# A change to a kernel

A Trainium2 kernel in raw Bass. Each change is traced through the code before it is run; then its result is given, and at the end why.

## The inputs

From the reference program:

~~~python
kernel_name = 'mk_xattn_ffn_d1_seqx_r4_6b7252'
~~~

The reference program's inputs, by name, type and shape:

~~~text
x: float32 [2, 512, 1024]
ctx_4096: float32 [2, 1024, 1024]
L0_xattn_x1_scale: float32 [1]
L0_xattn_x1_zp: float32 [1]
L0_xattn_x2_scale: float32 [1]
L0_xattn_x2_zp: float32 [1]
L0_ffn_gate_w: float32 [8, 1024]
L0_ffn_base_w: float32 [1024, 1024]
L0_ffn_base_b: float32 [1024]
L0_ffn_lora_A: float32 [8, 16, 1024]
L0_ffn_lora_B: float32 [8, 1024, 16]
~~~

## The kernel

This version passes the check below. Parts that the changes do not touch are left out, as marked.

~~~python
from contextlib import ExitStack
import concourse.bass as bass
from concourse import mybir
F32 = mybir.dt.float32
F32R = mybir.dt.float32r
F16 = mybir.dt.float16
I16 = mybir.dt.int16
U16 = mybir.dt.uint16
U32 = mybir.dt.uint32
ALU = mybir.AluOpType
ACT = mybir.ActivationFunctionType
P = 128
HALF = 512
CENTRE = 128.0
QMAX = 255.0
EPS = 1e-5
SCALING = 2.0
RING = 4
QSLOTS = 3
POOL_SCALED = (2, 5)
ACT_X = (1, 2, 3)
WARM_UP = 20
def xattn_ffn(nc, x, ctx, scales, w_t, ag_t, b_t, base_b, out):
    NB, S, D = x.shape
    S2 = ctx.shape[1]
    TILES = NB * S // P
    TPB = S // P
    KT = D // P
    CT = S2 // P
    AG = ag_t.shape[1] // KT
    ER = b_t.shape[0]
    E = AG - ER
    R = ER // E
# ... lines 34 to 38 left out
    place = [(nc.sbuf_base + 63) // 64 * 64]
    def sb(name, shape, dt, at=None):
        size = mybir.dt.size(dt)
        for n in shape[1:]:
            size *= n
        where = place[0] if at is None else at
        if at is None:
            place[0] += (size + 31) // 32 * 32
        return nc.alloc_sbuf_tensor_at(name, shape, dt, offset=where)
    with ExitStack() as stack:
        def psum(name, shape, dt=F32):
            return stack.enter_context(nc.psum_tensor(name, shape, dt))
        def sem(name):
            return stack.enter_context(nc.semaphore(name))
        x_sb = sb("x_sb", [P, TILES, D], F32)
# ... lines 54 to 77 left out
        ones = sb("ones", [P, P], F16)
# ... lines 79 to 82 left out
        q_in = sb("q_in", [P, 4], F32)
        q_rec = sb("q_rec", [P, 4], F32)
# ... lines 85 to 89 left out
        mv = sb("mv", [P, 2, TILES, 2], F32)
        r0 = sb("r0", [P, 2, TILES], F32)
        r_v = sb("r_v", [P, 2, TILES], F32)
        r_h = sb("r_h", [P, 2, TILES], F32)
        rstd = sb("rstd", [P, 2, TILES], F32)
        qa = sb("qa", [P, TILES], F32)
        qn = sb("qn", [P, TILES], F32)
        qb = sb("qb", [P, TILES], F32)
        rowsum = sb("rowsum", [P, TILES], F32)
        rowfix = sb("rowfix", [P, TILES], F32)
        low_g = sb("low_g", [P, AG], F32)
        top = sb("top", [P, 8], F32)
        top_i = sb("top_i", [P, 8], U32)
        ex = sb("ex", [P, 1], F32)
        den = sb("den", [P, 1], F32)
# ... lines 105 to 111 left out
        ps_g = psum("ps_g", [P, HALF])
        ffn_bank = [ps_odd, ps_even]
        def att_bank(t):
            return ps_odd if t == 1 else ps_even if t == 2 else ps_att
        def y_bank(t, g):
            return ps_g if (t, g) == (0, 1) else ps_t
        ps_th = ps_t[:, :].bitcast(F16)
        low_t = ps_g[:, HALF - P:HALF]
        x0_rest = sem("x0_rest")
        x_in = [sem(f"x_in{t}") for t in range(TILES)]
        spare_in = [sem(f"spare_in{k}") for k in range(TPB)]
        ring_in = [sem(f"ring_in{r}") for r in range(RING)]
        w_in = [sem(f"w_in{k}") for k in range(KT)]
        ag_in = sem("ag_in")
        b_in = sem("b_in")
        q_loaded = sem("q_loaded")
        stored = sem("stored")
        consts = sem("consts")
        q_ready = sem("q_ready")
        ss_ready = sem("ss_ready")
        dve_step = sem("dve_step")
        pool_step = sem("pool_step")
        var_ready = [sem(f"var_ready{i}") for i in range(2)]
        logv_ready = [sem(f"logv_ready{i}") for i in range(2)]
        r0_ready = [sem(f"r0_ready{i}") for i in range(2)]
        qb_ready = sem("qb_ready")
        qx_ready = [sem(f"qx_ready{t}") for t in range(TILES)]
        c1_ready = sem("c1_ready")
        c1t_psum = sem("c1t_psum")
        c1t_in = {t: sem(f"c1t_in{t}") for t in range(TPB, TILES)}
        c1t_ready = sem("c1t_ready")
        rowsum_ready = sem("rowsum_ready")
        rowfix_ready = sem("rowfix_ready")
# ... lines 145 to 154 left out
        y_ready = sem("y_ready")
        bias_added = [sem(f"bias_added{t}") for t in range(TILES)]
        yt_psum = sem("yt_psum")
# ... lines 158 to 177 left out
        def context_raw(k):
            return x_sb[:, TPB + k, :] if k < TPB else ring[:, k % RING, :]
        def context_landed(eng, k):
            if k < TPB:
                eng.wait_ge(spare_in[k], 16)
            else:
                eng.wait_ge(ring_in[k % RING], 16 * (k // RING))
        def context_scaled(eng, k):
            if k in POOL_SCALED:
                eng.wait_ge(cpool_ready, POOL_SCALED.index(k) + 1)
            else:
                eng.wait_ge(cact_ready, act_scaled.index(k) + 1)
        def rows_of(part, t, k):
            return yt[:, t % 2, part, k, :]
        block = stack.enter_context(nc.Block())
        @block.sync
        def _(sp):
            def load_x(t):
                if t >= TPB:
                    context_scaled(sp, t - TPB)
                if t == 0:
                    for h in range(2):
                        cols = slice(h * HALF, (h + 1) * HALF)
                        sp.dma_start(x_sb[:, 0, cols], x_d[0][:, cols]).then_inc(x_in[0] if h == 0 else x0_rest, 16)
                    return
                if t == TPB:
                    for i in range(2, TPB):
                        sp.wait_ge(zfix_added[i], 16)
                if t == 1:
                    sp.wait_ge(consts, 4 + E)
                sp.dma_start(x_sb[:, t, :], x_d[t]).then_inc(x_in[t], 16)
            def load_context(k):
                if k == 1:
                    sp.wait_ge(consts, 4 + E)
                if k < TPB:
                    sp.dma_start(context_raw(k), ctx_d[k]).then_inc(spare_in[k], 16)
                    return
                if k >= 2 * RING:
                    context_scaled(sp, k - RING)
                sp.dma_start(context_raw(k), ctx_d[k]).then_inc(ring_in[k % RING], 16)
            def transpose_c1(t):
                sp.wait_ge(c1_ready, t + 1)
                sp.wait_ge(att_done, t - 3)
                sp.dma_start(c1t[:, t % 4], c1[:, t % 4, :], transpose=True).then_inc(c1t_in[t], 16)
            def load_ag():
                sp.dma_start(ag_raw[:, :], ag_t).then_inc(ag_in, 16)
            def load_w(k):
                sp.dma_start(w_raw[:, k, :], w_d[k]).then_inc(w_in[k], 16)
            def load_b():
                sp.dma_start(b_raw[:, :], b_t).then_inc(b_in, 16)
            def store(t, h):
                cols = slice(h * HALF, (h + 1) * HALF)
                sp.wait_ge(out_ready, 2 * t + h + 1)
                sp.dma_start(out_d[t][:, cols], x_sb[:, t, cols]).then_inc(stored, 16)
            load_x(0)
            for k in range(0, 2):
                load_x(k + 1)
                load_context(k)
            for k in range(2, 7):
                load_context(k)
            load_x(3)
            load_context(7)
            load_context(8)
            load_b()
            load_w(0)
            load_ag()
            for k in range(1, 8):
                load_w(k)
            load_x(4)
            for k in range(9, 15):
                load_context(k)
            for k in range(5, 8):
                load_x(k)
            load_context(15)
            store(0, 0)
# ... lines 253 to 273 left out
        def _(pool):
            steps = [0]
            def chain(ins):
                steps[0] += 1
                ins.then_inc(pool_step, 1)
                pool.wait_ge(pool_step, steps[0])
            pool.memset(eps[:, :], EPS).then_inc(consts, 1)
            chain(pool.memset(ident_f[:, :], 0.0))
            pool.affine_select(out=ident_f[:, :], in_=ident_f[:, :], compare_op=ALU.not_equal, fill=1.0, base=0,
                               pattern=[[-1, P]], channel_multiplier=1).then_inc(consts, 1)
            pool.wait_ge(consts, 2)
            pool.tensor_copy(ident_h[:, :], ident_f[:, :]).then_inc(consts, 1)
            pool.memset(ones[:, :], 1.0).then_inc(consts, 1)
            for e in range(E):
                pool.memset(iota[:, e:e + 1], float(e)).then_inc(consts, 1)
            def scale_context(k):
                pool.wait_ge(q_ready, 1)
                context_landed(pool, k)
                if k >= QSLOTS:
                    pool.wait_ge(c2_ready, k - QSLOTS + 1)
                pool.tensor_scalar(qc[:, k % QSLOTS, :], context_raw(k), q_rec[:, 2:3], q_in[:, 3:4],
                                   ALU.mult, ALU.add).then_inc(cpool_ready, 1)
            def add_zfix(t):
                pool.wait_ge(zfix_ready, 2 * (t // TPB) + 2)
                pool.wait_ge(qx_ready[t], 1)
                pool.dma_start(x_sb[:, t, :], zfix[:, :], accum_op=ALU.add).then_inc(zfix_added[t], 16)
            def add_bias(t):
                pool.wait_ge(y_ready, t + 1)
                pool.dma_start(x_sb[:, t, :], base_b.rearrange("(a d) -> a d", a=1).broadcast_to([P, D]),
                               accum_op=ALU.add).then_inc(bias_added[t], 16)
            for k in POOL_SCALED:
                scale_context(k)
            add_zfix(2)
            add_zfix(3)
            for t in range(TPB - 1):
                add_bias(t)
            for t in range(TPB, TILES):
                add_zfix(t)
                add_bias(t - 1)
            add_bias(TILES - 1)
        @block.scalar
        def _(act):
            def first_guess(ln, t):
                act.wait_ge(var_ready[ln], t + 1)
                act.activation(ln_v[:, ln, t:t + 1], mv[:, ln, t, 1:2], ACT.Ln,
                               bias=eps[:, :]).then_inc(logv_ready[ln], 1)
                act.wait_ge(logv_ready[ln], t + 1)
                act.activation(r0[:, ln, t:t + 1], ln_v[:, ln, t:t + 1], ACT.Exp,
                               scale=-0.5).then_inc(r0_ready[ln], 1)
            def scale_context(k):
                act.wait_ge(q_ready, 1)
                context_landed(act, k)
                if k >= QSLOTS:
                    act.wait_ge(c2_ready, k - QSLOTS + 1)
                act.activation(qc[:, k % QSLOTS, :], context_raw(k), ACT.Relu, bias=q_in[:, 3:4],
                               scale=q_rec[:, 2:3]).then_inc(cact_ready, 1)
            def scale_x(t):
                act.wait_ge(qb_ready, t + 1)
                if t >= 2:
                    act.wait_ge(c1_ready, t - 1)
                act.activation(qx[:, t % 2, :], x_sb[:, t, :], ACT.Relu, bias=qb[:, t:t + 1],
                               scale=qa[:, t:t + 1]).then_inc(qx_ready[t], 1)
            def take_c1t(t):
                act.wait_ge(c1t_psum, t + 1)
                act.activation(c1t[:, t].rearrange("p k m -> p (k m)"), ps_th, ACT.Copy,
                               bias=-CENTRE if t == 0 else 0.0).then_inc(c1t_ready, 1)
            def zero_point_row(t):
                act.wait_ge(c1_ready, t + 1)
                act.activation(junk[:, :], c1[:, t % 4, :], ACT.Copy, bias=-CENTRE if t == 0 else 0.0,
                               accum_out=rowsum[:, t:t + 1]).then_inc(rowsum_ready, 1)
                if t == 0:
                    act.wait_ge(ss_ready, 1)
                act.wait_ge(rowsum_ready, t + 1)
                act.mul(rowfix[:, t:t + 1], rowsum[:, t:t + 1], ssd2).then_inc(rowfix_ready, 1)
            def zero_point_columns(b):
                act.wait_ge(colsum_psum, b + 1)
                if b == 0:
                    act.wait_ge(ss_ready, 1)
                else:
                    act.wait_ge(x1_first, 2)
                    for t in range(2, TPB):
                        act.wait_ge(zfix_added[t], 16)
                for h in range(2):
                    act.activation(zfix[:, h * HALF:(h + 1) * HALF], ps_even[h][:, :], ACT.Identity, bias=ssdd,
                                   scale=ssd1).then_inc(zfix_ready, 1)
            def split_w_hi(k):
                act.wait_ge(w_in[k], 16)
                act.activation(w_hi[:, k, :], w_raw[:, k, :], ACT.Copy).then_inc(whi_ready, 1)
            def split_b_hi():
                act.wait_ge(b_in, 16)
                act.activation(b_hi[:, :], b_raw[:, :], ACT.Copy).then_inc(bhi_ready, 1)
            def split_ag_hi():
                act.wait_ge(ag_in, 16)
                act.activation(ag[:, :, 0, :], ag_raw[:, :].rearrange("p (k n) -> p k n", k=KT),
                               ACT.Copy).then_inc(ag_hi_ready, 1)
            def split_y_hi(t, g):
                act.wait_ge(yt_psum, 2 * t + g + 1)
                if t >= 2:
                    act.wait_ge(ffn_done, t - 1)
                if t == 1:
                    act.wait_ge(ag_ready, 1)
                act.activation(yt[:, t % 2, 0, 4 * g:4 * g + 4, :].rearrange("p k m -> p (k m)"), y_bank(t, g)[:, :],
                               ACT.Copy).then_inc(yhi_ready, 1)
            def exp_gate(t):
                act.wait_ge(top_ready, t + 1)
                act.activation(ex[:, :], top[:, 0:1], ACT.Exp, bias=top[:, 1:2], scale=-1.0).then_inc(ex_ready, 1)
            def split_low_hi(t):
                act.wait_ge(lowt_psum, t + 1)
                if t >= 1:
                    act.wait_ge(ffn_done, t)
                act.activation(lt_hi[:, :], low_t, ACT.Copy).then_inc(lthi_ready, 1)
            act.dma_start(q_in[:, :], scales.rearrange("(a b) -> a b", a=1).broadcast_to([P, 4])).then_inc(q_loaded, 16)
            act.preload_act_table_set("natural_log_exp_and_others")
            act.wait_ge(consts, 1)
            first_guess(0, 0)
            first_guess(0, 1)
# ... lines 390 to 400 left out
            scale_x(2)
            zero_point_columns(0)
            scale_x(3)
            take_c1t(2)
            take_c1t(3)
            first_guess(1, 0)
            split_w_hi(0)
            split_ag_hi()
            split_b_hi()
            split_y_hi(0, 0)
            split_w_hi(1)
            split_y_hi(0, 1)
            split_w_hi(2)
            first_guess(1, 1)
            for k in range(3, 6):
                split_w_hi(k)
            split_y_hi(1, 0)
            split_w_hi(6)
            split_w_hi(7)
            split_y_hi(1, 1)
            first_guess(1, 2)
            scale_context(8)
            exp_gate(0)
            scale_context(9)
            zero_point_row(0)
            split_low_hi(0)
            exp_gate(1)
            zero_point_row(1)
# ... lines 429 to 432 left out
            scale_context(11)
            split_low_hi(1)
            scale_x(4)
            scale_context(12)
            scale_context(13)
            first_guess(1, 3)
            exp_gate(2)
            scale_context(14)
            scale_context(15)
            zero_point_row(2)
            split_y_hi(3, 0)
            split_low_hi(2)
            zero_point_row(3)
# ... lines 446 to 448 left out
            first_guess(0, 7)
            split_y_hi(3, 1)
            scale_x(5)
            exp_gate(3)
            split_low_hi(3)
            first_guess(1, 4)
            scale_x(7)
            split_y_hi(4, 0)
            scale_x(6)
            split_y_hi(4, 1)
            first_guess(1, 5)
            zero_point_row(4)
            zero_point_row(5)
            split_y_hi(5, 0)
            exp_gate(4)
            split_low_hi(4)
            split_y_hi(5, 1)
            first_guess(1, 6)
            split_y_hi(6, 0)
            zero_point_row(6)
            split_y_hi(6, 1)
            exp_gate(5)
            split_low_hi(5)
            first_guess(1, 7)
            exp_gate(6)
            split_y_hi(7, 0)
            split_low_hi(6)
            split_y_hi(7, 1)
            exp_gate(7)
            split_low_hi(7)
            zero_point_row(7)
        @block.vector
        def _(dve):
            steps = [0]
            def chain(ins):
                steps[0] += 1
                ins.then_inc(dve_step, 1)
                dve.wait_ge(dve_step, steps[0])
            def quant_reciprocals():
                dve.wait_ge(q_loaded, 16)
                chain(dve.reciprocal(q_rec[:, :], q_in[:, :]))
                dve.tensor_scalar(q_d[:, :], q_in[:, :], -1.0, CENTRE, ALU.mult, ALU.add).then_inc(q_ready, 1)
            def quant_constants():
                dve.wait_ge(q_ready, 1)
                chain(dve.tensor_scalar(ss, q_in[:, 0:1], q_in[:, 2:3], None, ALU.mult))
                chain(dve.tensor_scalar(ssd1, ss, q_d[:, 1:2], None, ALU.mult))
                chain(dve.tensor_scalar(ssd2, ss, q_d[:, 3:4], None, ALU.mult))
                dve.tensor_scalar(ssdd, ssd1, q_d[:, 3:4], float(S2), ALU.mult, ALU.mult).then_inc(ss_ready, 1)
            def variance(ln, t):
                if ln == 0:
                    dve.wait_ge(x_in[t], 16)
                elif t < 2:
                    dve.wait_ge(x1_first, t + 1)
                else:
                    dve.wait_ge(att_taken, 2 * t + 2)
                dve.bn_stats(stats[:, ln, t, 0, :], x_sb[:, t, 0:HALF]).then_inc(dve_step, 1)
                steps[0] += 1
                if ln == 0 and t == 0:
                    dve.wait_ge(x0_rest, 16)
                chain(dve.bn_stats(stats[:, ln, t, 1, :], x_sb[:, t, HALF:D]))
                dve.bn_aggr(mv[:, ln, t, :], stats[:, ln, t, :, :].rearrange("p a b -> p (a b)")).then_inc(var_ready[ln], 1)
            def sharpen(ln, t):
                g = r0[:, ln, t:t + 1]
                dve.wait_ge(r0_ready[ln], t + 1)
                chain(dve.tensor_scalar(r_v[:, ln, t:t + 1], mv[:, ln, t, 1:2], EPS, g, ALU.add, ALU.mult))
                chain(dve.tensor_scalar(r_h[:, ln, t:t + 1], r_v[:, ln, t:t + 1], g, -0.5, ALU.mult, ALU.mult))
                chain(dve.tensor_scalar(rstd[:, ln, t:t + 1], r_h[:, ln, t:t + 1], 1.5, g, ALU.add, ALU.mult))
            def x_constants(t):
                sharpen(0, t)
                if t == 0:
                    dve.wait_ge(q_ready, 1)
                if t == 0:
                    chain(dve.tensor_scalar(qa[:, t:t + 1], rstd[:, 0, t:t + 1], q_rec[:, 0:1], None, ALU.mult))
                    dve.tensor_scalar(qb[:, t:t + 1], mv[:, 0, t, 0:1], qa[:, t:t + 1], q_in[:, 1:2],
                                      ALU.mult, ALU.subtract).then_inc(qb_ready, 1)
                    return
                chain(dve.tensor_scalar(qn[:, t:t + 1], rstd[:, 0, t:t + 1], q_rec[:, 0:1], -1.0, ALU.mult, ALU.mult))
                dve.tensor_scalar(qa[:, t:t + 1], rstd[:, 0, t:t + 1], q_rec[:, 0:1], None,
                                  ALU.mult).then_inc(dve_step, 1)
                steps[0] += 1
                dve.tensor_scalar(qb[:, t:t + 1], mv[:, 0, t, 0:1], qn[:, t:t + 1], q_in[:, 1:2],
                                  ALU.mult, ALU.add).then_inc(qb_ready, 1)
            def scale_first_x():
                dve.wait_ge(qb_ready, 1)
                dve.wait_ge(dve_step, steps[0])
                dve.tensor_scalar(qx[:, 0, :], x_sb[:, 0, :], qa[:, 0:1], qb[:, 0:1],
                                  ALU.mult, ALU.subtract).then_inc(qx_ready[0], 1)
            def cut_x(t):
                dve.wait_ge(qx_ready[t], 1)
                if t >= 4:
                    dve.wait_ge(c1t_psum, t - 3)
                    dve.wait_ge(rowsum_ready, t - 3)
                if t == 0:
                    dve.tensor_scalar(c1[:, 0, :], qx[:, 0, :], 0.0, QMAX, ALU.max, ALU.min).then_inc(c1_ready, 1)
                else:
                    dve.tensor_scalar(c1[:, t % 4, :], qx[:, t % 2, :], QMAX, -CENTRE,
                                      ALU.min, ALU.add).then_inc(c1_ready, 1)
            def cut_context(k):
                context_scaled(dve, k)
                if k >= CT:
                    dve.wait_ge(att_done, TPB)
                    dve.wait_ge(colsum_psum, 1)
                dve.tensor_scalar(c2[:, k % CT, :], qc[:, k % QSLOTS, :], QMAX, -CENTRE,
                                  ALU.min, ALU.add).then_inc(c2_ready, 1)
            def add_attention(t):
                dve.wait_ge(att_done, t + 1)
                if t == 0:
                    dve.wait_ge(ss_ready, 1)
                elif t > 1:
                    dve.wait_ge(zfix_added[t], 16)
                for h in range(2):
                    cols = slice(h * HALF, (h + 1) * HALF)
                    dve.scalar_tensor_tensor(out=x_sb[:, t, cols], in0=att_bank(t)[h][:, :], scalar=ss,
                                             in1=x_sb[:, t, cols], op0=ALU.mult, op1=ALU.add).then_inc(att_taken, 1)
            def add_zfix(t):
                dve.wait_ge(zfix_ready, 2)
                dve.wait_ge(att_taken, 2 * t + 2)
                dve.tensor_tensor(x_sb[:, t, :], x_sb[:, t, :], zfix[:, :], ALU.add).then_inc(x1_first, 1)
            def sum_context(k):
                a = c2[:, 0, :] if k == 1 else csum[:, :]
                if k > 1:
                    dve.wait_ge(csum_ready, k - 1)
                dve.wait_ge(c2_ready, CT + k + 1)
                dve.tensor_tensor(csum[:, :], a, c2[:, k, :], ALU.add).then_inc(csum_ready, 1)
            def normalise_x1(t):
                sharpen(1, t)
                if t >= 1:
                    dve.wait_ge(yt_psum, 2 * t)
                dve.tensor_scalar(y[:, :], x_sb[:, t, :], mv[:, 1, t, 0:1], rstd[:, 1, t:t + 1],
                                  ALU.subtract, ALU.mult).then_inc(y_ready, 1)
            def split_y_lo(t, g):
                dve.wait_ge(yhi_ready, 2 * t + g + 1)
                ks = slice(4 * g, 4 * g + 4)
                dve.tensor_tensor(yt[:, t % 2, 1, ks, :].rearrange("p k m -> p (k m)"), y_bank(t, g)[:, :],
                                  yt[:, t % 2, 0, ks, :].rearrange("p k m -> p (k m)").bitcast(F32),
                                  ALU.subtract).then_inc(ylo_ready, 1)
            def split_w_lo(k):
                dve.wait_ge(whi_ready, k + 1)
                dve.tensor_tensor(w_lo[:, k, :], w_raw[:, k, :], w_hi[:, k, :].bitcast(F32),
                                  ALU.subtract).then_inc(wlo_ready, 1)
            def split_b_lo():
                dve.wait_ge(bhi_ready, 1)
                dve.tensor_tensor(b_lo[:, :], b_raw[:, :], b_hi[:, :].bitcast(F32),
                                  ALU.subtract).then_inc(blo_ready, 1)
            def split_ag_lo():
                dve.wait_ge(ag_hi_ready, 1)
                dve.tensor_tensor(ag[:, :, 1, :], ag_raw[:, :].rearrange("p (k n) -> p k n", k=KT),
                                  ag[:, :, 0, :].bitcast(F32), ALU.subtract).then_inc(ag_ready, 1)
            def top_logits(t):
                dve.wait_ge(ag_done, t + 1)
                if t >= 1:
                    dve.wait_ge(loww_ready, t)
                chain(dve.tensor_copy(low_g[:, :], ps_g[:, 0:AG]))
                chain(dve.tensor_tensor(low_g[:, :], low_g[:, :], ps_g[:, AG:2 * AG], ALU.add))
                dve.max(top[:, :], low_g[:, ER:AG]).then_inc(top_ready, 1)
            def weigh_low(t):
                dve.wait_ge(top_ready, t + 1)
                chain(dve.max_index(top_i[:, :], top[:, :], low_g[:, ER:AG]))
                dve.wait_ge(ex_ready, t + 1)
                chain(dve.tensor_scalar(den[:, :], ex[:, :], 1.0, 1.0 / SCALING, ALU.add, ALU.mult))
                dve.reciprocal(w0[:, :], den[:, :]).then_inc(dve_step, 1)
                steps[0] += 1
                chain(dve.scalar_tensor_tensor(out=hot[:, 0, :], in0=iota[:, :], scalar=top_i[:, 1:2],
                                               in1=ex[:, :].broadcast_to([P, E]), op0=ALU.is_equal, op1=ALU.mult))
                chain(dve.scalar_tensor_tensor(out=hot[:, 1, :], in0=iota[:, :], scalar=top_i[:, 0:1],
                                               in1=hot[:, 0, :], op0=ALU.is_equal, op1=ALU.add))
                if t >= 1:
                    dve.wait_ge(lowt_psum, t)
                dve.scalar_tensor_tensor(out=low_w[:, :].rearrange("p (e r) -> p e r", e=E),
                                         in0=low_g[:, 0:ER].rearrange("p (e r) -> p e r", e=E), scalar=w0[:, :],
                                         in1=hot[:, 1, :].unsqueeze(2).broadcast_to([P, E, R]),
                                         op0=ALU.mult, op1=ALU.mult).then_inc(loww_ready, 1)
            def split_low_lo(t):
                dve.wait_ge(lthi_ready, t + 1)
                dve.tensor_tensor(lt_lo[:, :], low_t, lt_hi[:, :].bitcast(F32), ALU.subtract).then_inc(ltlo_ready, 1)
            def finish_tile(t):
                dve.wait_ge(bias_added[t], 16)
                dve.wait_ge(rowfix_ready, t + 1)
                for h in range(2):
                    dve.wait_ge(ffn_done if h else ffn_half, t + 1)
                    cols = slice(h * HALF, (h + 1) * HALF)
                    dve.scalar_tensor_tensor(out=x_sb[:, t, cols], in0=ffn_bank[t % 2][h][:, :],
                                             scalar=rowfix[:, t:t + 1], in1=x_sb[:, t, cols],
                                             op0=ALU.add, op1=ALU.add).then_inc(out_ready, 1)
            quant_reciprocals()
            variance(0, 0)
            quant_constants()
            x_constants(0)
            variance(0, 1)
            scale_first_x()
            cut_x(0)
            variance(0, 2)
            cut_context(0)
            x_constants(1)
            cut_context(1)
            cut_x(1)
            cut_context(2)
            x_constants(2)
            for k in range(3, 6):
                cut_context(k)
            variance(0, 3)
            cut_context(6)
            cut_context(7)
            x_constants(3)
            cut_x(2)
            add_attention(0)
            add_zfix(0)
            cut_x(3)
            variance(1, 0)
            add_attention(1)
            normalise_x1(0)
            add_zfix(1)
            variance(1, 1)
            split_y_lo(0, 0)
            split_ag_lo()
            split_y_lo(0, 1)
            normalise_x1(1)
            split_w_lo(0)
            split_b_lo()
            split_w_lo(1)
            add_attention(2)
            split_y_lo(1, 0)
            variance(1, 2)
            top_logits(0)
            split_w_lo(2)
            split_w_lo(3)
            split_y_lo(1, 1)
            normalise_x1(2)
            weigh_low(0)
            top_logits(1)
            for k in range(4, 8):
                split_w_lo(k)
            split_low_lo(0)
            weigh_low(1)
            variance(0, 4)
            finish_tile(0)
            split_y_lo(2, 0)
            x_constants(4)
            cut_context(8)
            cut_context(9)
            sum_context(1)
            cut_context(10)
            split_y_lo(2, 1)
            sum_context(2)
# ... lines 693 to 698 left out
            cut_context(12)
            top_logits(2)
            sum_context(4)
            weigh_low(2)
            cut_context(13)
            cut_context(14)
            normalise_x1(3)
            cut_context(15)
            finish_tile(1)
            sum_context(5)
            sum_context(6)
            split_y_lo(3, 0)
            sum_context(7)
            split_low_lo(2)
            variance(0, 5)
            variance(0, 6)
            variance(0, 7)
            x_constants(5)
            x_constants(6)
            split_y_lo(3, 1)
            top_logits(3)
            cut_x(5)
            weigh_low(3)
            add_attention(4)
            variance(1, 4)
            x_constants(7)
            normalise_x1(4)
            finish_tile(2)
            split_y_lo(4, 0)
            split_low_lo(3)
            add_attention(5)
            cut_x(6)
            split_y_lo(4, 1)
            variance(1, 5)
            cut_x(7)
            finish_tile(3)
            normalise_x1(5)
            top_logits(4)
            weigh_low(4)
            split_y_lo(5, 0)
            split_y_lo(5, 1)
            split_low_lo(4)
            add_attention(6)
            variance(1, 6)
            normalise_x1(6)
            split_y_lo(6, 0)
            split_y_lo(6, 1)
            finish_tile(4)
            top_logits(5)
            weigh_low(5)
            add_attention(7)
            split_low_lo(5)
            variance(1, 7)
            normalise_x1(7)
            top_logits(6)
            weigh_low(6)
            finish_tile(5)
            split_y_lo(7, 0)
            split_low_lo(6)
            split_y_lo(7, 1)
# ... lines 759 to 764 left out
        def _(pe):
            t_bank_free = [None]
            def wait_t_bank():
                if t_bank_free[0] is not None:
                    pe.wait_ge(*t_bank_free[0])
            def warm_up():
                for _i in range(WARM_UP):
                    pe.matmul(ps_g[:, :], ones[:, :], ones[:, :].unsqueeze(1).broadcast_to([P, HALF // P, P]),
                              start=True, stop=True)
            def keep_warm(n):
                for _i in range(n):
                    pe.matmul(ps_g[:, :], ones[:, :], ones[:, :].unsqueeze(1).broadcast_to([P, HALF // P, P]),
                              start=True, stop=True)
            def transpose_c1(t):
                wait_t_bank()
                pe.wait_ge(c1_ready, t + 1)
                for k in range(KT):
                    ins = pe.transpose(ps_th[:, k * P:(k + 1) * P], c1[:, t % 4, k * P:(k + 1) * P], ident_h[:, :])
                ins.then_inc(c1t_psum, 1)
                t_bank_free[0] = (c1t_ready, t + 1)
            def transpose_y(t, g):
                if y_bank(t, g) is ps_t:
                    wait_t_bank()
                pe.wait_ge(y_ready, t + 1)
                for k in range(4 * g, 4 * g + 4):
                    ins = pe.transpose(y_bank(t, g)[:, (k % 4) * P:(k % 4 + 1) * P], y[:, k * P:(k + 1) * P], ident_f[:, :])
                ins.then_inc(yt_psum, 1)
                if y_bank(t, g) is ps_t:
                    t_bank_free[0] = (ylo_ready, 2 * t + g + 1)
            def attention(t, k):
                pe.wait_ge(c2_ready, CT * (t // TPB) + k + 1)
                if k == 0:
                    if t < TPB:
                        pe.wait_ge(c1t_ready, t + 1)
                    else:
                        pe.wait_ge(c1t_in[t], 16)
                    if t == 2:
                        pe.wait_ge(zfix_ready, 2)
                    if t == 3:
                        pe.wait_ge(att_taken, 2)
                    if t >= TPB:
                        pe.wait_ge(att_taken, 2 * t)
                for h in range(2):
                    ins = pe.matmul(att_bank(t)[h][:, :], c1t[:, t % 4, k, :], c2[:, k, h * HALF:(h + 1) * HALF],
                                    start=(k == 0), stop=(k == CT - 1))
                if k == CT - 1:
                    ins.then_inc(att_done, 1)
            def column_sums_first(k):
                pe.wait_ge(c2_ready, k + 1)
                for h in range(2):
                    ins = pe.matmul(ps_even[h][:, :], ones[:, :], c2[:, k, h * HALF:(h + 1) * HALF],
                                    start=(k == 0), stop=(k == CT - 1))
                if k == CT - 1:
                    ins.then_inc(colsum_psum, 1)
            def column_sums_second():
                pe.wait_ge(csum_ready, CT - 1)
                pe.wait_ge(out_ready, 4)
                for h in range(2):
                    ins = pe.matmul(ps_even[h][:, :], ones[:, :], csum[:, h * HALF:(h + 1) * HALF],
                                    start=True, stop=True)
                ins.then_inc(colsum_psum, 1)
# ... lines 826 to 844 left out
            def bank_free(t):
                if t == 0:
                    pe.wait_ge(att_taken, 4)
                elif t == 1:
                    pe.wait_ge(att_taken, 6)
                else:
                    pe.wait_ge(out_ready, 2 * (t - 1))
                    if t == 3:
                        pe.wait_ge(zfix_ready, 4)
            def one_pass(t, k, part, w, halves, start):
                for h in halves:
                    pe.matmul(ffn_bank[t % 2][h][:, :], rows_of(part, t, k), w[:, k, h * HALF:(h + 1) * HALF],
                              start=start, stop=False)
            def base_high(t, k):
                if k == 0:
                    bank_free(t)
                if k % 4 == 0:
                    pe.wait_ge(ylo_ready, 2 * t + k // 4 + 1)
                pe.wait_ge(whi_ready, k + 1)
                one_pass(t, k, 0, w_hi, (0, 1), k == 0)
                one_pass(t, k, 1, w_hi, (0, 1), False)
            def base_low(t, k):
                pe.wait_ge(wlo_ready, k + 1)
                one_pass(t, k, 0, w_lo, (0, 1), False)
            def base(t, k, halves=(0, 1)):
                if k == 0:
                    bank_free(t)
                if k % 4 == 0:
                    pe.wait_ge(ylo_ready, 2 * t + k // 4 + 1)
                one_pass(t, k, 0, w_hi, halves, k == 0)
                one_pass(t, k, 0, w_lo, halves, False)
                one_pass(t, k, 1, w_hi, halves, False)
            def transpose_low(t):
                pe.wait_ge(loww_ready, t + 1)
                if t == 0:
                    pe.wait_ge(top_ready, 2)
                else:
                    pe.wait_ge(ltlo_ready, t)
                pe.transpose(low_t, low_w[:, :], ident_f[:, :]).then_inc(lowt_psum, 1)
            def lora(t, h):
                if h == 0:
                    pe.wait_ge(ltlo_ready, t + 1)
                    if t == 0:
                        pe.wait_ge(blo_ready, 1)
                cols = slice(h * HALF, (h + 1) * HALF)
                bank = ffn_bank[t % 2][h][:, :]
                pe.matmul(bank, lt_hi[:, :], b_hi[:, cols], start=False, stop=False)
                pe.matmul(bank, lt_hi[:, :], b_lo[:, cols], start=False, stop=False)
                ins = pe.matmul(bank, lt_lo[:, :], b_hi[:, cols], start=False, stop=True)
                ins.then_inc(ffn_done if h else ffn_half, 1)
            pe.wait_ge(consts, 4)
            warm_up()
            keep_warm(14)
            transpose_c1(0)
            keep_warm(10)
            column_sums_first(0)
            column_sums_first(1)
            attention(0, 0)
            transpose_c1(1)
            attention(0, 1)
            attention(0, 2)
# ... lines 906 to 1062 left out
_SCALES = ("L0_xattn_x1_scale", "L0_xattn_x1_zp", "L0_xattn_x2_scale", "L0_xattn_x2_zp")
def kernel(**inputs):
# ... lines 1065 to 1082 left out
    aps = {name: nc.dram_tensor(name, a.shape, _mybir.dt.from_np(a.dtype), kind="ExternalInput").ap()
           for name, a in laid.items()}
    out = nc.dram_tensor("out_x", x.shape, _mybir.dt.float32, kind="ExternalOutput").ap()
# ... lines 1086 to 1090 left out
~~~

## The check

Each version is built for the chip and then run in the instruction-level simulator with its race detector on. The run must end, and the outputs must be finite and agree with the reference within bounds. A version can fail by a data race, a semaphore race, a deadlock, NaN or inf, wrong values, a read of memory that it has not written, or a refusal by the build. The simulator fills memory that was never written with NaN and refuses most reads of bytes that still belong to an earlier tile.

## Change 1, to the kernel above

~~~diff
--- before.py
+++ after.py
@@ -19,7 +19,10 @@
 QSLOTS = 3
 POOL_SCALED = (2, 5)
 ACT_X = (1, 2, 3)
-WARM_UP = 20
+WARM_UP = 16
+BEHIND_X = {2: ("x", 1), 3: ("x", 2)}
+BEHIND_CONTEXT = {1: ("x", 0), 2: ("c", 0), 3: ("c", 1), 4: ("c", 2), 5: ("c", 3), 6: ("c", 4), 7: ("x", 3)}
+BEHIND_W = {0: ("c", 6), 1: ("c", 7), 2: ("w", 0), 3: ("w", 1), 4: ("w", 2), 5: ("w", 3), 6: ("w", 4), 7: ("w", 5)}
 def xattn_ffn(nc, x, ctx, scales, w_t, ag_t, b_t, base_b, out):
     NB, S, D = x.shape
     S2 = ctx.shape[1]
@@ -95,6 +98,7 @@
         qa = sb("qa", [P, TILES], F32)
         qn = sb("qn", [P, TILES], F32)
         qb = sb("qb", [P, TILES], F32)
+        nmr = sb("nmr", [P, TILES], F32)
         rowsum = sb("rowsum", [P, TILES], F32)
         rowfix = sb("rowfix", [P, TILES], F32)
         low_g = sb("low_g", [P, AG], F32)
@@ -134,7 +138,9 @@
         var_ready = [sem(f"var_ready{i}") for i in range(2)]
         logv_ready = [sem(f"logv_ready{i}") for i in range(2)]
         r0_ready = [sem(f"r0_ready{i}") for i in range(2)]
+        qb_first = sem("qb_first")
         qb_ready = sem("qb_ready")
+        norm_ready = sem("norm_ready")
         qx_ready = [sem(f"qx_ready{t}") for t in range(TILES)]
         c1_ready = sem("c1_ready")
         c1t_psum = sem("c1t_psum")
@@ -192,6 +198,13 @@
         block = stack.enter_context(nc.Block())
         @block.sync
         def _(sp):
+            def landed(kind, n):
+                if kind == "x":
+                    sp.wait_ge(x_in[n] if n else x0_rest, 16)
+                elif kind == "c":
+                    context_landed(sp, n)
+                else:
+                    sp.wait_ge(w_in[n], 16)
             def load_x(t):
                 if t >= TPB:
                     context_scaled(sp, t - TPB)
@@ -203,12 +216,14 @@
                 if t == TPB:
                     for i in range(2, TPB):
                         sp.wait_ge(zfix_added[i], 16)
-                if t == 1:
-                    sp.wait_ge(consts, 4 + E)
+                if t in BEHIND_X:
+                    landed(*BEHIND_X[t])
                 sp.dma_start(x_sb[:, t, :], x_d[t]).then_inc(x_in[t], 16)
             def load_context(k):
-                if k == 1:
+                if k == 0:
                     sp.wait_ge(consts, 4 + E)
+                if k in BEHIND_CONTEXT:
+                    landed(*BEHIND_CONTEXT[k])
                 if k < TPB:
                     sp.dma_start(context_raw(k), ctx_d[k]).then_inc(spare_in[k], 16)
                     return
@@ -222,6 +237,7 @@
             def load_ag():
                 sp.dma_start(ag_raw[:, :], ag_t).then_inc(ag_in, 16)
             def load_w(k):
+                landed(*BEHIND_W[k])
                 sp.dma_start(w_raw[:, k, :], w_d[k]).then_inc(w_in[k], 16)
             def load_b():
                 sp.dma_start(b_raw[:, :], b_t).then_inc(b_in, 16)
@@ -230,19 +246,22 @@
                 sp.wait_ge(out_ready, 2 * t + h + 1)
                 sp.dma_start(out_d[t][:, cols], x_sb[:, t, cols]).then_inc(stored, 16)
             load_x(0)
-            for k in range(0, 2):
-                load_x(k + 1)
+            load_context(0)
+            load_x(1)
+            load_context(1)
+            load_context(2)
+            load_x(2)
+            load_context(3)
+            load_context(4)
+            load_x(3)
+            for k in range(5, CT):
                 load_context(k)
-            for k in range(2, 7):
-                load_context(k)
-            load_x(3)
-            load_context(7)
-            load_context(8)
-            load_b()
             load_w(0)
             load_ag()
-            for k in range(1, 8):
+            for k in range(1, KT):
                 load_w(k)
+            load_b()
+            load_context(8)
             load_x(4)
             for k in range(9, 15):
                 load_context(k)
@@ -293,22 +312,57 @@
                     pool.wait_ge(c2_ready, k - QSLOTS + 1)
                 pool.tensor_scalar(qc[:, k % QSLOTS, :], context_raw(k), q_rec[:, 2:3], q_in[:, 3:4],
                                    ALU.mult, ALU.add).then_inc(cpool_ready, 1)
+            def newton(ln, t):
+                g = r0[:, ln, t:t + 1]
+                pool.wait_ge(r0_ready[ln], t + 1)
+                chain(pool.tensor_scalar(r_v[:, ln, t:t + 1], mv[:, ln, t, 1:2], EPS, g, ALU.add, ALU.mult))
+                chain(pool.tensor_scalar(r_h[:, ln, t:t + 1], r_v[:, ln, t:t + 1], g, -0.5, ALU.mult, ALU.mult))
+                chain(pool.tensor_scalar(rstd[:, ln, t:t + 1], r_h[:, ln, t:t + 1], 1.5, g, ALU.add, ALU.mult))
+            def x_constants(t):
+                pool.wait_ge(q_ready, 1)
+                newton(0, t)
+                chain(pool.tensor_scalar(qn[:, t:t + 1], rstd[:, 0, t:t + 1], q_rec[:, 0:1], -1.0, ALU.mult, ALU.mult))
+                pool.tensor_scalar(qa[:, t:t + 1], rstd[:, 0, t:t + 1], q_rec[:, 0:1], None,
+                                   ALU.mult).then_inc(pool_step, 1)
+                steps[0] += 1
+                pool.tensor_scalar(qb[:, t:t + 1], mv[:, 0, t, 0:1], qn[:, t:t + 1], q_in[:, 1:2],
+                                   ALU.mult, ALU.add).then_inc(qb_ready, 1)
+                pool.wait_ge(pool_step, steps[0])
+            def y_constants(t):
+                newton(1, t)
+                pool.tensor_scalar(nmr[:, t:t + 1], mv[:, 1, t, 0:1], rstd[:, 1, t:t + 1], -1.0,
+                                   ALU.mult, ALU.mult).then_inc(norm_ready, 1)
             def add_zfix(t):
                 pool.wait_ge(zfix_ready, 2 * (t // TPB) + 2)
                 pool.wait_ge(qx_ready[t], 1)
                 pool.dma_start(x_sb[:, t, :], zfix[:, :], accum_op=ALU.add).then_inc(zfix_added[t], 16)
             def add_bias(t):
                 pool.wait_ge(y_ready, t + 1)
+                if t == 0:
+                    pool.wait_ge(b_in, 16)
                 pool.dma_start(x_sb[:, t, :], base_b.rearrange("(a d) -> a d", a=1).broadcast_to([P, D]),
                                accum_op=ALU.add).then_inc(bias_added[t], 16)
-            for k in POOL_SCALED:
-                scale_context(k)
+            x_constants(1)
+            scale_context(2)
+            x_constants(2)
+            scale_context(5)
+            x_constants(3)
             add_zfix(2)
             add_zfix(3)
-            for t in range(TPB - 1):
-                add_bias(t)
+            y_constants(0)
+            y_constants(1)
+            add_bias(0)
+            y_constants(2)
+            add_bias(1)
+            x_constants(4)
+            y_constants(3)
+            add_bias(2)
+            x_constants(5)
             for t in range(TPB, TILES):
+                if t < TPB + 2:
+                    x_constants(t + 2)
                 add_zfix(t)
+                y_constants(t)
                 add_bias(t - 1)
             add_bias(TILES - 1)
         @block.scalar
@@ -328,7 +382,7 @@
                 act.activation(qc[:, k % QSLOTS, :], context_raw(k), ACT.Relu, bias=q_in[:, 3:4],
                                scale=q_rec[:, 2:3]).then_inc(cact_ready, 1)
             def scale_x(t):
-                act.wait_ge(qb_ready, t + 1)
+                act.wait_ge(qb_ready, t)
                 if t >= 2:
                     act.wait_ge(c1_ready, t - 1)
                 act.activation(qx[:, t % 2, :], x_sb[:, t, :], ACT.Relu, bias=qb[:, t:t + 1],
@@ -366,6 +420,12 @@
                 act.wait_ge(ag_in, 16)
                 act.activation(ag[:, :, 0, :], ag_raw[:, :].rearrange("p (k n) -> p k n", k=KT),
                                ACT.Copy).then_inc(ag_hi_ready, 1)
+            def normalise_x1(t):
+                act.wait_ge(norm_ready, t + 1)
+                if t >= 1:
+                    act.wait_ge(yt_psum, 2 * t)
+                act.activation(y[:, :], x_sb[:, t, :], ACT.Identity, bias=nmr[:, t:t + 1],
+                               scale=rstd[:, 1, t:t + 1]).then_inc(y_ready, 1)
             def split_y_hi(t, g):
                 act.wait_ge(yt_psum, 2 * t + g + 1)
                 if t >= 2:
@@ -404,6 +464,7 @@
             take_c1t(2)
             take_c1t(3)
             first_guess(1, 0)
+            normalise_x1(0)
             split_w_hi(0)
             split_ag_hi()
             split_b_hi()
@@ -412,6 +473,7 @@
             split_y_hi(0, 1)
             split_w_hi(2)
             first_guess(1, 1)
+            normalise_x1(1)
             for k in range(3, 6):
                 split_w_hi(k)
             split_y_hi(1, 0)
@@ -419,6 +481,7 @@
             split_w_hi(7)
             split_y_hi(1, 1)
             first_guess(1, 2)
+            normalise_x1(2)
             scale_context(8)
             exp_gate(0)
             scale_context(9)
@@ -436,6 +499,7 @@
             scale_context(12)
             scale_context(13)
             first_guess(1, 3)
+            normalise_x1(3)
             exp_gate(2)
             scale_context(14)
             scale_context(15)
@@ -452,11 +516,13 @@
             exp_gate(3)
             split_low_hi(3)
             first_guess(1, 4)
+            normalise_x1(4)
             scale_x(7)
             split_y_hi(4, 0)
             scale_x(6)
             split_y_hi(4, 1)
             first_guess(1, 5)
+            normalise_x1(5)
             zero_point_row(4)
             zero_point_row(5)
             split_y_hi(5, 0)
@@ -464,12 +530,14 @@
             split_low_hi(4)
             split_y_hi(5, 1)
             first_guess(1, 6)
+            normalise_x1(6)
             split_y_hi(6, 0)
             zero_point_row(6)
             split_y_hi(6, 1)
             exp_gate(5)
             split_low_hi(5)
             first_guess(1, 7)
+            normalise_x1(7)
             exp_gate(6)
             split_y_hi(7, 0)
             split_low_hi(6)
@@ -507,29 +575,20 @@
                     dve.wait_ge(x0_rest, 16)
                 chain(dve.bn_stats(stats[:, ln, t, 1, :], x_sb[:, t, HALF:D]))
                 dve.bn_aggr(mv[:, ln, t, :], stats[:, ln, t, :, :].rearrange("p a b -> p (a b)")).then_inc(var_ready[ln], 1)
-            def sharpen(ln, t):
-                g = r0[:, ln, t:t + 1]
-                dve.wait_ge(r0_ready[ln], t + 1)
-                chain(dve.tensor_scalar(r_v[:, ln, t:t + 1], mv[:, ln, t, 1:2], EPS, g, ALU.add, ALU.mult))
-                chain(dve.tensor_scalar(r_h[:, ln, t:t + 1], r_v[:, ln, t:t + 1], g, -0.5, ALU.mult, ALU.mult))
-                chain(dve.tensor_scalar(rstd[:, ln, t:t + 1], r_h[:, ln, t:t + 1], 1.5, g, ALU.add, ALU.mult))
-            def x_constants(t):
-                sharpen(0, t)
-                if t == 0:
-                    dve.wait_ge(q_ready, 1)
-                if t == 0:
-                    chain(dve.tensor_scalar(qa[:, t:t + 1], rstd[:, 0, t:t + 1], q_rec[:, 0:1], None, ALU.mult))
-                    dve.tensor_scalar(qb[:, t:t + 1], mv[:, 0, t, 0:1], qa[:, t:t + 1], q_in[:, 1:2],
-                                      ALU.mult, ALU.subtract).then_inc(qb_ready, 1)
-                    return
-                chain(dve.tensor_scalar(qn[:, t:t + 1], rstd[:, 0, t:t + 1], q_rec[:, 0:1], -1.0, ALU.mult, ALU.mult))
-                dve.tensor_scalar(qa[:, t:t + 1], rstd[:, 0, t:t + 1], q_rec[:, 0:1], None,
-                                  ALU.mult).then_inc(dve_step, 1)
-                steps[0] += 1
-                dve.tensor_scalar(qb[:, t:t + 1], mv[:, 0, t, 0:1], qn[:, t:t + 1], q_in[:, 1:2],
-                                  ALU.mult, ALU.add).then_inc(qb_ready, 1)
+            def sharpen():
+                g = r0[:, 0, 0:1]
+                dve.wait_ge(r0_ready[0], 1)
+                chain(dve.tensor_scalar(r_v[:, 0, 0:1], mv[:, 0, 0, 1:2], EPS, g, ALU.add, ALU.mult))
+                chain(dve.tensor_scalar(r_h[:, 0, 0:1], r_v[:, 0, 0:1], g, -0.5, ALU.mult, ALU.mult))
+                chain(dve.tensor_scalar(rstd[:, 0, 0:1], r_h[:, 0, 0:1], 1.5, g, ALU.add, ALU.mult))
+            def first_x_constants():
+                sharpen()
+                dve.wait_ge(q_ready, 1)
+                chain(dve.tensor_scalar(qa[:, 0:1], rstd[:, 0, 0:1], q_rec[:, 0:1], None, ALU.mult))
+                dve.tensor_scalar(qb[:, 0:1], mv[:, 0, 0, 0:1], qa[:, 0:1], q_in[:, 1:2],
+                                  ALU.mult, ALU.subtract).then_inc(qb_first, 1)
             def scale_first_x():
-                dve.wait_ge(qb_ready, 1)
+                dve.wait_ge(qb_first, 1)
                 dve.wait_ge(dve_step, steps[0])
                 dve.tensor_scalar(qx[:, 0, :], x_sb[:, 0, :], qa[:, 0:1], qb[:, 0:1],
                                   ALU.mult, ALU.subtract).then_inc(qx_ready[0], 1)
@@ -570,12 +629,6 @@
                     dve.wait_ge(csum_ready, k - 1)
                 dve.wait_ge(c2_ready, CT + k + 1)
                 dve.tensor_tensor(csum[:, :], a, c2[:, k, :], ALU.add).then_inc(csum_ready, 1)
-            def normalise_x1(t):
-                sharpen(1, t)
-                if t >= 1:
-                    dve.wait_ge(yt_psum, 2 * t)
-                dve.tensor_scalar(y[:, :], x_sb[:, t, :], mv[:, 1, t, 0:1], rstd[:, 1, t:t + 1],
-                                  ALU.subtract, ALU.mult).then_inc(y_ready, 1)
             def split_y_lo(t, g):
                 dve.wait_ge(yhi_ready, 2 * t + g + 1)
                 ks = slice(4 * g, 4 * g + 4)
@@ -633,36 +686,31 @@
             quant_reciprocals()
             variance(0, 0)
             quant_constants()
-            x_constants(0)
+            first_x_constants()
             variance(0, 1)
             scale_first_x()
             cut_x(0)
             variance(0, 2)
             cut_context(0)
-            x_constants(1)
             cut_context(1)
             cut_x(1)
             cut_context(2)
-            x_constants(2)
             for k in range(3, 6):
                 cut_context(k)
             variance(0, 3)
             cut_context(6)
             cut_context(7)
-            x_constants(3)
             cut_x(2)
             add_attention(0)
             add_zfix(0)
             cut_x(3)
             variance(1, 0)
             add_attention(1)
-            normalise_x1(0)
             add_zfix(1)
             variance(1, 1)
             split_y_lo(0, 0)
             split_ag_lo()
             split_y_lo(0, 1)
-            normalise_x1(1)
             split_w_lo(0)
             split_b_lo()
             split_w_lo(1)
@@ -673,7 +721,6 @@
             split_w_lo(2)
             split_w_lo(3)
             split_y_lo(1, 1)
-            normalise_x1(2)
             weigh_low(0)
             top_logits(1)
             for k in range(4, 8):
@@ -683,7 +730,6 @@
             variance(0, 4)
             finish_tile(0)
             split_y_lo(2, 0)
-            x_constants(4)
             cut_context(8)
             cut_context(9)
             sum_context(1)
@@ -702,7 +748,6 @@
             weigh_low(2)
             cut_context(13)
             cut_context(14)
-            normalise_x1(3)
             cut_context(15)
             finish_tile(1)
             sum_context(5)
@@ -713,16 +758,12 @@
             variance(0, 5)
             variance(0, 6)
             variance(0, 7)
-            x_constants(5)
-            x_constants(6)
             split_y_lo(3, 1)
             top_logits(3)
             cut_x(5)
             weigh_low(3)
             add_attention(4)
             variance(1, 4)
-            x_constants(7)
-            normalise_x1(4)
             finish_tile(2)
             split_y_lo(4, 0)
             split_low_lo(3)
@@ -732,7 +773,6 @@
             variance(1, 5)
             cut_x(7)
             finish_tile(3)
-            normalise_x1(5)
             top_logits(4)
             weigh_low(4)
             split_y_lo(5, 0)
@@ -740,7 +780,6 @@
             split_low_lo(4)
             add_attention(6)
             variance(1, 6)
-            normalise_x1(6)
             split_y_lo(6, 0)
             split_y_lo(6, 1)
             finish_tile(4)
@@ -749,7 +788,6 @@
             add_attention(7)
             split_low_lo(5)
             variance(1, 7)
-            normalise_x1(7)
             top_logits(6)
             weigh_low(6)
             finish_tile(5)
@@ -769,10 +807,6 @@
                     pe.wait_ge(*t_bank_free[0])
             def warm_up():
                 for _i in range(WARM_UP):
-                    pe.matmul(ps_g[:, :], ones[:, :], ones[:, :].unsqueeze(1).broadcast_to([P, HALF // P, P]),
-                              start=True, stop=True)
-            def keep_warm(n):
-                for _i in range(n):
                     pe.matmul(ps_g[:, :], ones[:, :], ones[:, :].unsqueeze(1).broadcast_to([P, HALF // P, P]),
                               start=True, stop=True)
             def transpose_c1(t):
@@ -894,9 +928,7 @@
                 ins.then_inc(ffn_done if h else ffn_half, 1)
             pe.wait_ge(consts, 4)
             warm_up()
-            keep_warm(14)
             transpose_c1(0)
-            keep_warm(10)
             column_sums_first(0)
             column_sums_first(1)
             attention(0, 0)
~~~

### Trace

**Step 1. The hunks.**
- Constants: `WARM_UP` 20 to 16; tables `BEHIND_X`, `BEHIND_CONTEXT`, `BEHIND_W` added.
- `nmr` [P, 8] F32 added; semaphores `qb_first` and `norm_ready` added.
- SP: `landed` added; the `consts` waits move; loads are reordered; `load_b` and context 8 now follow the weights.
- Pool: `newton`, `x_constants(1..7)`, `y_constants(0..7)` added over `r_v`, `r_h`, `rstd`, `qn`, `qa`, `qb`, `nmr`; `add_bias(0)` also waits `b_in`.
- ACT: `scale_x` waits `qb_ready` at t instead of t + 1; `normalise_x1(0..7)` added, writing `y`.
- DVE: `x_constants`, `normalise_x1` and general `sharpen` go; `first_x_constants` remains for tile 0.
- PE: `keep_warm` and its two calls go; they wrote `ps_g`.

**Step 2. Sizes and SP loads.** Constants such as `load_x(4)` with `t == TPB` and weights 0 to 7 give TPB = 4, TILES = 8, CT = KT = 8. `nmr` takes 32 bytes a partition, and two semaphores are small beside the 256 on the core, of which some are reserved. Could a `landed` wait precede its own DMA? The order is x0, c0, x1, c1 (behind x0_rest), c2 (c0), x2 (x1), c3 (c1), c4 (c2), x3 (x2), c5 (c3), c6 (c4), c7 (x3). Each target was issued earlier. For c4, `context_landed` waits `ring_in[0]` at 16*(4//4) = 16, which is exactly that one DMA. Then w0 waits c6 (`ring_in[2]` 16), w1 waits c7, and w2 to w7 wait w0 to w5. None depends on compute other than Pool's constants, for which `load_context(0)` waits (`consts`). The next increment of `ring_in[2]` comes from c10, behind SP's own wait, so no other increment can meet it.

**Step 3. Late loads.** c8 waits `context_scaled(sp, 4)`, now after the weights and b. Could `load_b` being late close a loop? ACT `split_b_hi` and Pool `add_bias(0)` wait for it, but no load before b waits for either. `load_x(4)` waits `zfix_added[2]` and `[3]`; Pool issues those before any `y_constants` or `add_bias`. Whether `w_raw` shares bytes with another buffer is in lines left out. x1 still follows `consts, 4 + E`, because `load_context(0)` waits for it first on the same queue.

**Step 4. `qb_ready` counting.** Tile 0 now increments `qb_first`; Pool increments `qb_ready` for tiles 1, 2, ... in order. `scale_x(1)` waits 1, `scale_x(4)` waits 4, `scale_x(7)` waits 7: each is that tile's own increment. Pool's sequence is 1, 2, 3, 4, 5, 6, 7, the last two from `t < TPB + 2` at t = 4 and 5. ACT runs `scale_x(7)` before `scale_x(6)`; Pool reaches 7 without `qx_ready[6]`, because `add_zfix(6)` comes an iteration later. That closes.

**Step 5. Is `qa` complete when ACT passes `qb_ready`?** `qa` increments `pool_step` only, and `qb` follows without a wait. The Trainium skill's GPSIMD page says that each Q7 core starts N+1 only once its own share of N is done, and that an instruction completes when all eight are done. Hence `qb` cannot complete before `qa`. That page also warns about reading partitions that another core wrote; every operand here keeps its own partition. `qb` reads `qn`, which is chained. The unchained `qa` increment is counted by `steps[0] += 1`, and `pool.wait_ge(pool_step, steps[0])` follows.

**Step 6. Operands of the Pool arithmetic.** All are SBUF F32 [P, 1], none in PSUM. `q_rec` and `q_in` stand behind `q_ready`. `mv` is written by DVE `bn_aggr`; Pool waits `r0_ready`, ACT issued that after `logv_ready`, and before it came `var_ready`, so the write is ordered. In `newton` each of the three results is chained. `nmr` = mean * rstd * -1, and ACT computes x*rstd + nmr, which equals the old (x - mean)*rstd. `ACT.Identity` with pointer operands is the form of ACTIVATE that the ScalarE page gives: func(scale*in + bias).

**Step 7. `x_sb` and `y` in `normalise_x1`.** Does ACT read x1 after it is whole? `norm_ready` t+1 follows `r0_ready[1]`, `var_ready[1]`, and `variance(1, t)` waits `x1_first` for t below 2 or `att_taken, 2 * t + 2`. Yes. The bias DMA changes `x_sb[t]` after `y_ready`, which now means ACT has read it; DVE's reads were complete before `var_ready[1]`, since `chain` covers both `bn_stats`. For `y`, t = 3 waits `yt_psum` 6, both transposes of tile 2; t = 7 waits 14. No WAR gap remains.

**Step 8. Waits lost on DVE.** The removed blocks held `r0_ready`, `q_ready`, `yt_psum` and, through `chain`, `dve_step`. Does another DVE write lean on them? `split_y_lo` waits `yhi_ready`, behind ACT's `ffn_done`; `split_low_lo` waits `lthi_ready`, also behind `ffn_done`; `cut_x` has `qx_ready`, and for t >= 4 `c1t_psum` and `rowsum_ready`; `add_attention(1)` follows `cut_x(1)`, hence ACT's read of x. `scale_first_x` waits `qb_first` and `dve_step`. Tile 2's DMA accumulate waits `qx_ready[2]`, which reaches back through Pool to `var_ready[0]`. Nothing is left uncovered.

**Step 9. Cycle at the start.** Pool runs x1, context 2, x2, context 5, x3. x2 needs ACT `first_guess(0, 2)`, in lines left out. Could it stand behind ACT context 6, needing `c2_ready` 4? In the passing order DVE needed `x_constants(2)` before `cut_context(3)`, so that placement would already have hung. Context 5 needs `c2_ready` 3, and `cut_context(2)` needs only Pool's context 2. DVE's `variance(0, 3)` follows `cut_context(5)`, whose Pool scaling precedes x3. No cycle.

**Step 10. Middle tiles.** Pool: y0, y1, bias0, y2, bias1, x4, y3, bias2, x5. ACT's `normalise_x1(2)` stands before `exp_gate(0)`, which `weigh_low(0)` needs. y2 needs `variance(1, 2)`, placed on DVE before `top_logits(0)`; `yt_psum` 4 was already required by ACT's `split_y_hi(1, 1)`. x4 precedes y3 on Pool, and on ACT `scale_x(4)` precedes `first_guess(1, 3)`: the same order. DVE `finish_tile(0)` needs bias0, which stands before y2. `variance(1, 3)` lies in the DVE lines left out; printed `cut_context(12)` and what follows do not feed y3. No cycle is visible.

**Step 11. Late tiles.** At t = 4: x6, zfix4, y4, bias3. zfix4 needs `zfix_ready` 4, hence `out_ready` 4 from `finish_tile(1)`, whose bias1 is long issued. `add_attention(4)` then `variance(1, 4)` feed y4, which ACT's `normalise_x1(4)` awaits before `scale_x(7)`; x7 follows bias3, and bias3 needs only `y_ready` 4. At t = 5: `add_attention(5)` needs zfix5, which needs `qx_ready[5]`, set before `exp_gate(3)`. `finish_tile(3)` needs bias3, already issued. At t = 6: zfix6 needs `scale_x(6)`, which stands before `first_guess(1, 5)`. At t = 7: zfix7, y7, bias6, then bias7; y7 needs `variance(1, 7)`, which DVE reaches after `split_low_lo(5)`, and ACT issues `split_low_hi(5)` before `first_guess(1, 7)`. It ends.

**Step 12. PE.** Removing `keep_warm` removes only writes to `ps_g` that nothing printed reads; later groups start afresh. The two calls shown removed are the only ones the diff touches; a hidden call that it removed would also appear there. `transpose_c1(0)` still waits `c1_ready`.

**Step 13. Weighing.** No fault was found. The riskiest access is ACT's read of `rstd` and `nmr` with its write of `y`; `act.wait_ge(norm_ready, t + 1)` and `act.wait_ge(yt_psum, 2 * t)` close it. The remaining risk is the left-out PE order and placements. The forecast is that the version passes.

Verdict before the run: it passes the check (chance of passing: 87 in 100).

### Result

The version passed the check.

## Why change 1 passed

A near version deadlocked:

~~~text
DeadlockException: Deadlock detected!
simulate(): machine quiescent with 11 timeline(s) still parked — deadlock:
  Core 0: PL waits for ACT, ACT waits for PL.
  Core 0: PL is stuck at I-382 (TensorScalarPtr, kernel.py:318): r0_ready1 (Sem139) is 5 and must be >= 6. ACT I-682 (Activation, kernel.py:375) would add 1, but comes 9 instructions after I-668, where ACT is stuck; 2 more instructions would add to it.
  Core 0: ACT is stuck at I-668 (EventSemaphore, just before kernel.py:388): qb_ready (Sem141) is 6 and must be >= 7. PL I-402 (TensorScalarPtr, kernel.py:328) would add 1, but comes 11 instructions after I-382, where PL is stuck.
[cut]
~~~

From that version to this one:

~~~diff
--- before.py
+++ after.py
@@ -360,9 +360,9 @@
             x_constants(5)
             for t in range(TPB, TILES):
+                if t < TPB + 2:
+                    x_constants(t + 2)
                 add_zfix(t)
                 y_constants(t)
                 add_bias(t - 1)
-                if t < TPB + 2:
-                    x_constants(t + 2)
             add_bias(TILES - 1)
         @block.scalar
~~~

The most fragile place is the late order shared by Pool and ACT. ACT issues `scale_x(7)`, then `split_y_hi(4, 0)`, `scale_x(6)`, `split_y_hi(4, 1)` and `first_guess(1, 5)`. `scale_x(7)` waits `qb_ready` for 7, and Pool's `x_constants(7)` adds the seventh increment. Pool's `y_constants(5)` waits `r0_ready[1]` for 6, and `first_guess(1, 5)` adds the sixth.

In this version `x_constants(t + 2)` heads the loop body. At t = 5 Pool therefore issues x7 before `add_zfix(5)` and `y_constants(5)`. Its predecessor `add_bias(3)` waits only `y_ready` 4, and `first_guess(0, 7)` stands earlier on ACT. So `qb_ready` reaches 7, `scale_x(7)` runs, and ACT reaches `first_guess(1, 5)`.

The near version puts the same call after `add_bias(t - 1)`. At t = 5 Pool meets y5 first. Its message names this circle: Pool is stuck at I-382 with `r0_ready1` at 5 and 6 needed, while ACT is stuck at I-668 with `qb_ready` at 6 and 7 needed. Each missing increment stands behind the other engine's blocked wait.

The rule comes from the code's waits and the message: an increment placed behind a blocked wait on an in-order queue cannot arrive until that wait is met, and two such waits that need each other's increments never end. The message states it as "comes 11 instructions after I-382, where PL is stuck".

The trace in hindsight. The forecast was right. Step 11 decided it: "x7 follows bias3, and bias3 needs only `y_ready` 4" closes the wait of `scale_x(7)`. It did not spell out that `first_guess(1, 5)`, and so `y_constants(5)`, depends on that wait, and step 13 ranked another access as riskiest. 

Steps 9 and 10 rested partly on left-out ACT and DVE lines, and step 3 left the placement of `w_raw` open. The pass settles for the simulator that these hidden orders do not deadlock and that no race was reported there. It settles nothing about the chip.

To carry over. When per-tile constants move to another engine's queue, list each consumer's place in its queue, here ACT's `scale_x(7)` before `first_guess(1, 5)`, and check that the producer issues every constant before any wait whose increment stands behind that consumer.
